# A change to a kernel

A Trainium2 kernel in raw Bass. Each change is traced through the code before it is run; then its result is given, and at the end why.

## The inputs

From the reference program:

~~~python
kernel_name = 'mk_perceiver_d2_seqx_r2_d7f2dc'
~~~

The reference program's inputs, by name, type and shape:

~~~text
x: float32 [1, 512, 512]
ctx_1024: float32 [1, 8192, 512]
mask_S2_ik0: int32 [8192]
L0_xattn_qkv_w: float32 [1536, 512]
L0_xattn_proj_w: float32 [512, 512]
L0_xattn_proj_b: float32 [512]
L0_attn_sin: float32 [2048, 32]
L0_attn_cos: float32 [2048, 32]
L0_attn_decay: float32 [16, 2, 1]
L0_attn_Wq: float32 [512, 512]
L0_attn_Wv: float32 [512, 512]
L0_attn_Wo: float32 [512, 512]
L0_attn_Wg: float32 [512, 512]
L0_attn_ln_g: float32 [512]
L0_attn_ln_b: float32 [512]
L0_ffn_w_gate: float32 [1536, 512]
L0_ffn_w_up: float32 [1536, 512]
L0_ffn_w_down: float32 [512, 1536]
L1_xattn_Wq: float32 [512, 512]
L1_xattn_Wkv: float32 [64, 512]
L1_xattn_Wc: float32 [512, 512]
L1_attn_W_in: float32 [2320, 512]
L1_attn_conv_w: float32 [1280, 4]
L1_attn_conv_b: float32 [1280]
L1_attn_dt_bias: float32 [16]
L1_attn_A_log: float32 [16]
L1_attn_D: float32 [16]
L1_attn_norm_w: float32 [1024]
L1_attn_W_out: float32 [512, 1024]
L1_ffn_w1: float32 [2048, 512]
L1_ffn_conv_w: float32 [2048, 1, 3]
L1_ffn_conv_b: float32 [2048]
L1_ffn_w2: float32 [512, 2048]
~~~

## The kernel

This version passes the check below. Parts that the changes do not touch are left out, as marked.

~~~python
from contextlib import ExitStack
import concourse.bass as bass
from concourse import mybir
F32 = mybir.dt.float32
F16 = mybir.dt.float16
BF16 = mybir.dt.bfloat16
I32 = mybir.dt.int32
U32 = mybir.dt.uint32
ALU = mybir.AluOpType
ACT = mybir.ActivationFunctionType
AX = mybir.AxisListType
RMAX = bass.bass_isa.ReduceOp.max
RADD = bass.bass_isa.ReduceOp.add
P = 128
D = 512
DT = D // P
N = 512
NT = N // P
M = 8192
MT = M // P
CH = 4
NCH = MT // CH
PAIRS = NCH // 2
EPS = 1e-5
ROUND = 12582912.0
FF0 = 1536
F0T = FF0 // P
QB = 32
ATT_H = 16
DH = D // ATT_H
SSM_H = 16
SSM_P = 64
SSM_I = SSM_H * SSM_P
SSM_N = 128
CONV = SSM_I + 2 * SSM_N
CVT = CONV // P
IT = SSM_I // P
PROJ = 2 * SSM_I + 2 * SSM_N + SSM_H
FF1 = 2048
F1T = FF1 // P
NEG = -1e30
Q_SCALE = float(D // 8) ** -0.5
def layout(v, np):
    def arr(name):
        return np.asarray(v[name])
    def blocks32(w):
        o, i = w.shape
        return w.reshape(o // QB, QB, i // P, P // QB, QB).transpose(3, 1, 2, 0, 4).reshape(P, (i // P) * o)
    def columns(x):
        return x.reshape(-1, P).T
# ... lines 51 to 54 left out
    out = {
# ... lines 56 to 68 left out
        "Wk1T": np.tile(wkv[:DH].T, (1, P // DH)), "Wv1T": wkv[DH:].T,
# ... lines 70 to 78 left out
def perceiver_kernel(nc, a, out, stages=6, first=0):
    ctx = ExitStack()
    with ctx:
        def sb(name, shape, dt):
            return ctx.enter_context(nc.sbuf_tensor(name, shape, dt))
        def sem(name):
            return ctx.enter_context(nc.semaphore(name))
        X = sb("X", [P, NT, D], F32)
        XN = sb("XN", [P, NT, D], F32)
        XT = sb("XT", [P, DT, N], F32)
        IDENT = sb("IDENT", [P, P], F32)
        ONES = sb("ONES", [P, P], F32)
        MEANW = sb("MEANW", [P, P], F32)
        UPPER = sb("UPPER", [P, P], F32)
        IDENTB = sb("IDENTB", [P, P], BF16)
        FUTUREB = sb("FUTUREB", [P, P], BF16)
        ZROW = sb("ZROW", [1, D], F16)
        MASKI = sb("MASKI", [P, MT], I32)
        MASK = sb("MASK", [P, MT], F32)
        MASKC = sb("MASKC", [P, 2, CH], F32)
        EPSC = sb("EPSC", [P, 1], F32)
        STATS = sb("STATS", [P, NT, 6], F32)
        MV = sb("MV", [P, NT, 2], F32)
        STD = sb("STD", [P, NT], F32)
        RSTD = sb("RSTD", [P, NT], F32)
        COLS = sb("COLS", [P, 64], F32)
        SM = sb("SM", [P, 64], F32)
        arena = sb("arena", [P, 178 * 256], F32)
        PS = ctx.enter_context(nc.psum_tensor("PS", [P, 8, 512], F32))
        def view(at, shape, dt=F32):
            size = 2 if dt in (F16, BF16) else 4
            n = 1
            for s in shape:
                n *= s
            v = arena[:, at // 4:(at + n * size) // 4]
            if dt != F32:
                v = v.bitcast(dt)
            if len(shape) == 1:
                return v
            if len(shape) == 2:
                return v.rearrange("p (a b) -> p a b", a=shape[0])
            return v.rearrange("p (a b c) -> p a b c", a=shape[0], b=shape[1])
        K = 1024
# ... lines 122 to 139 left out
        def settle(eng):
            eng.sem_inc(settled, 1)
        def layernorm_dve(dve, stage, link, finish=True):
            stage -= first
            if stage:
                dve.wait_ge(x_done, NT * stage)
            for t in range(NT):
                dve.bn_stats(STATS[:, t, :], X[:, t, :]).then_inc(ln_stats, 1)
            dve.wait_ge(ln_stats, NT * (stage + 1))
            for t in range(NT):
                dve.bn_aggr(MV[:, t, :], STATS[:, t, :]).then_inc(ln_var, 1)
            dve.wait_ge(ln_std, stage + 1)
            dve.reciprocal(RSTD[:, :], STD[:, :]).then_inc(ln_rstd, 1)
            dve.wait_ge(ln_rstd, stage + 1)
            for t in range(NT):
                ins = dve.tensor_scalar(XN[:, t, :], X[:, t, :], MV[:, t, 0:1], RSTD[:, t:t + 1],
                                        ALU.subtract, ALU.mult)
                if finish:
                    ins.then_inc(ln_xn, 1)
                else:
                    ins.then_inc(dve_order, 1)
                    link.add(1)
        def layernorm_act(act, stage):
            stage -= first
            act.wait_ge(ln_var, NT * (stage + 1))
            act.activation(STD[:, :], MV[:, :, 1], ACT.Sqrt, bias=EPSC[:, 0:1]).then_inc(ln_std, 1)
        def transpose_x_pe(pe, stage):
            stage -= first
            pe.wait_ge(ln_xn, NT * (stage + 1))
            for c in range(DT):
                for t in range(NT):
                    ins = pe.transpose(PS[:, c, t * P:(t + 1) * P], XN[:, t, c * P:(c + 1) * P], IDENT[:, :])
                ins.then_inc(xt_psum, 1)
        def transpose_x_act(act, stage):
            stage -= first
            for c in range(DT):
                act.wait_ge(xt_psum, DT * stage + c + 1)
                act.copy(XT[:, c, :], PS[:, c, :]).then_inc(xt_ready, 1)
        class Order:
            def __init__(self, eng, s):
                self.eng, self.s, self.n = eng, s, 0
            def add(self, n):
                self.n += n
            def __call__(self, ins):
                self.n += 1
                ins.then_inc(self.s, 1)
                self.eng.wait_ge(self.s, self.n)
            def note(self, ins):
                self.n += 1
                ins.then_inc(self.s, 1)
            def wait(self):
                self.eng.wait_ge(self.s, self.n)
        ST = view(0, [MT, N])
        CR = view(128 * K, [2, CH, 512])
        CHI = view(144 * K, [2, CH, 512], F16)
        CLO = view(152 * K, [2, CH, 512], F16)
        QHI = view(160 * K, [DT, N], F16)
        QLO = view(164 * K, [DT, N], F16)
        PHI = view(160 * K, [CH, N], F16)
        PLO = view(172 * K, [CH, N], F16)
        PSUMS = view(164 * K, [N])
        RUNMAX = view(168 * K, [N])
        COLMAX = view(170 * K, [N])
        WQ = view(0, [DT, D])
        WK = view(8 * K, [DT, D])
        WQK = view(16 * K, [DT, D])
        WVT = XN
        PROJT = XT
        O = view(0, [NT, D])
        Z = view(8 * K, [DT, D])
        BIAS = view(16 * K, [D])
# ... lines 211 to 241 left out
        BANKS = 8
        AHEAD_SPLIT = 2
        AHEAD_TILES = CH + 1
        AHEAD_BANK = BANKS
        def s0_sp(sp):
# ... lines 247 to 256 left out
            sp.dma_start(PROJT[:, :, :], a["projT0"].rearrange("(t p) c -> p t c", p=P)).then_inc(w_in[0], 16)
            sp.wait_ge(s0_hi, NCH + AHEAD_SPLIT)
            sp.wait_ge(s0_lo, NCH + AHEAD_SPLIT)
            with sp.Fori(0, PAIRS) as i:
                for b in range(2):
# ... lines 262 to 312 left out
        def s0_act(act, link):
            layernorm_act(act, 0)
            for c in range(DT):
                act.wait_ge(s0_wqk_psum, c + 1)
                act.copy(WQK[:, c, :], PS[:, 4 + c, :]).then_inc(s0_wqk, 1)
            transpose_x_act(act, 0)
            for c in range(DT):
# ... lines 320 to 327 left out
            with act.Fori(0, PAIRS) as i:
                for b in range(2):
                    c = i * 2 + b
                    for j in range(CH):
                        k = c * CH + j
                        act.wait_ge(s0_shift, k + 1)
                        act.activation(ST[:, k, :], ST[:, k, :], ACT.Exp).then_inc(s0_exp, 1)
                        act.wait_ge(s0_exp, k + 1)
                        act.wait_ge(s0_pv, k + 2)
                        settle(act)
                        act.copy(PHI[:, j, :], ST[:, k, :]).then_inc(s0_p_hi, 1)
            for c in range(DT):
                act.wait_ge(s0_z_psum, c + 1)
                act.copy(Z[:, c, :], PS[:, 4 + c, :]).then_inc(s0_z, 1)
        def s0_dve(dve, link):
            layernorm_dve(dve, 0, link)
# ... lines 344 to 350 left out
            with dve.Fori(0, PAIRS) as i:
                for b in range(2):
                    for j in range(CH):
                        k = (i * 2 + b) * CH + j
                        dve.wait_ge(s0_copied, k + 1 + AHEAD_BANK)
                        dve.wait_ge(s0_max, k + 1)
                        dve.tensor_tensor(RUNMAX, ST[:, k, :], RUNMAX, ALU.max).then_inc(s0_max, 1)
            dve.wait_ge(s0_mask, 1)
            dve.memset(PSUMS, 0.0).then_inc(s0_sum, 1)
# ... lines 360 to 388 left out
        def s0_pe(pe):
# ... lines 390 to 438 left out
            for t in range(NT):
                ins = pe.matmul(PS[:, t, :], ZROW[:, 0:P], ZROW[:, :], start=False, stop=True)
            ins.then_inc(s0_close, 1)
            pe.wait_ge(s0_sum, MT + 1)
            for t in range(NT):
                ins = pe.matmul(PS[:, 4, t:t + 1], PSUMS[:, t * P:(t + 1) * P], ONES[:, 0:1], start=True, stop=True)
            ins.then_inc(s0_den, 1)
            pe.wait_ge(w_in[0], 64)
# ... lines 447 to 458 left out
        RW = view(0, [4, DT, D])
        STATE = view(32 * K, [DT, N])
        Y = view(40 * K, [DT, N])
        GATE = view(48 * K, [DT, N])
        SQ = view(56 * K, [DT, N])
        RSTDB = view(64 * K, [N])
        LAM, LNG, LNB = SM[:, 0:DT], SM[:, DT:2 * DT], SM[:, 2 * DT:3 * DT]
# ... lines 466 to 476 left out
        def s1_sp(sp):
            sp.wait_ge(x_done, NT * (1 - first))
            for n, name in enumerate(("WvT", "WqT", "WgT", "WoT")):
                sp.dma_start(RW[:, n], a[name].rearrange("(t p) c -> p t c", p=P)).then_inc(w_in[1], 16)
            for dst, name in ((LAM, "lam"), (LNG, "lng"), (LNB, "lnb")):
                sp.dma_start(dst, a[name]).then_inc(w_in[1], 16)
        def s1_pool(pool, link):
            pass
        def s1_act(act, link):
            layernorm_act(act, 1)
            transpose_x_act(act, 1)
            for e in range(DT):
                act.wait_ge(s1_proj, 3 * e + 3)
                act.activation(GATE[:, e, :], PS[:, (3 * e + 2) % 8, :], ACT.Silu).then_inc(s1_gate, 1)
            for e in range(DT):
                act.wait_ge(s1_cent, e + 1)
                act.activation(SQ[:, e, :], Y[:, e, :], ACT.Square).then_inc(s1_sq, 1)
            act.wait_ge(s1_var, 1)
            act.activation(RSTDB, PS[:, 5, :], ACT.Sqrt, bias=EPSC[:, 0:1]).then_inc(s1_std, 1)
        def s1_dve(dve, link):
            layernorm_dve(dve, 1, link)
            dve.wait_ge(w_in[1], 7 * 16)
            for e in range(DT):
                dve.wait_ge(s1_proj, 3 * e + 1)
                dve.tensor_tensor_scan(STATE[:, e, :], LAM[:, e:e + 1].to_broadcast([P, N]), PS[:, (3 * e) % 8, :],
                                       0.0, ALU.mult, ALU.add).then_inc(s1_state, 1)
                dve.wait_ge(s1_state, e + 1)
# ... lines 504 to 510 left out
            dve.wait_ge(s1_std, 1)
            dve.reciprocal(RSTDB, RSTDB).then_inc(s1_rstd, 1)
            dve.wait_ge(s1_rstd, 1)
            dve.wait_ge(s1_gate, DT)
# ... lines 515 to 550 left out
        FW = view(0, [3, F0T * D])
        FRAW = view(72 * K, [F0T * D])
        UP = view(96 * K, [F0T, N])
        GT = view(120 * K, [F0T, N])
        SG = view(144 * K, [F0T, N])
        NBLK = F0T * D // QB
        BSC = view(168 * K, [NBLK])
        BRC = view(169 * K, [NBLK])
        UPW = FW[:, 0].rearrange("p (t o) -> p t o", t=DT)
        GTW = FW[:, 1].rearrange("p (t o) -> p t o", t=DT)
        DNW = FW[:, 2].rearrange("p (t o) -> p t o", t=F0T)
        AM = COLS[:, 8:13]
        AR = COLS[:, 16:21]
        SC = COLS[:, 24:29]
        RC = COLS[:, 32:37]
# ... lines 566 to 577 left out
        def s2_sp(sp):
            sp.wait_ge(x_done, NT * (2 - first))
            for n, name in enumerate(("upB", "gateB", "downB")):
                if n:
                    sp.wait_ge(s2_rawfree, n)
                sp.dma_start(FRAW, a[name]).then_inc(s2_raw, 16)
        def s2_pool(pool, link):
            for n in range(5):
                pool.wait_ge(s2_mag, n + 1)
                pool.partition_all_reduce(AR[:, n:n + 1], AM[:, n:n + 1], P, RMAX).then_inc(s2_all, 1)
        def s2_act(act, link):
            layernorm_act(act, 2)
            transpose_x_act(act, 2)
            for g in range(F0T):
                act.wait_ge(s2_up_psum, g + 1)
                act.copy(UP[:, g, :], PS[:, (2 * g) % 8, :]).then_inc(s2_up, 1)
            act.wait_ge(s2_gtq, 1)
            act.activation(SG, GT, ACT.Sigmoid).then_inc(s2_sig, 1)
        def s2_dve(dve, link):
            def scale_of(n, qmax):
                dve.wait_ge(s2_all, n + 1)
                link(dve.tensor_scalar(SC[:, n:n + 1], AR[:, n:n + 1], 1.0 / qmax, 1e-12, ALU.mult, ALU.max))
                link(dve.reciprocal(RC[:, n:n + 1], SC[:, n:n + 1]))
            def quantise(v, n):
                link(dve.tensor_scalar(v, v, RC[:, n:n + 1], ROUND, ALU.mult, ALU.add))
                return dve.tensor_scalar(v, v, ROUND, SC[:, n:n + 1], ALU.subtract, ALU.mult)
            def magnitude(n, v):
                dve.tensor_reduce(AM[:, n:n + 1], v, AX.XY, ALU.max, apply_absolute_value=True).then_inc(s2_mag, 1)
            def dequantise(n):
                dve.wait_ge(s2_raw, 16 * (n + 1))
                w = FRAW.rearrange("p (k s) -> p k s", s=QB)
                link(dve.tensor_reduce(BSC, w, AX.X, ALU.max, apply_absolute_value=True))
                link(dve.tensor_scalar(BSC, BSC, 1.0 / 7.0, 1e-12, ALU.mult, ALU.max))
                link(dve.reciprocal(BRC, BSC))
                link(dve.tensor_tensor(w, w, BRC.unsqueeze(2).to_broadcast([P, NBLK, QB]), ALU.mult))
                link(dve.tensor_scalar(FRAW, FRAW, ROUND, ROUND, ALU.add, ALU.subtract))
                link(dve.tensor_tensor(w, w, BSC.unsqueeze(2).to_broadcast([P, NBLK, QB]), ALU.mult))
                dve.transpose(FW[:, n, :], FRAW).then_inc(s2_w, 1)
                dve.wait_ge(s2_w, n + 1)
                dve.sem_inc(s2_rawfree, 1)
# ... lines 618 to 669 left out
                    ins = pe.matmul(PS[:, t, :], GT[:, g, t * P:(t + 1) * P], DNW[:, g, :],
                                    start=(g == 0), stop=(g == F0T - 1))
                ins.then_inc(out_psum, 1)
        WQ1 = view(0, [DT, D])
        WK1 = view(8 * K, [DT, P])
        WV1 = view(10 * K, [DT, DH])
        WC1 = view(12 * K, [DT, D])
        QS = view(20 * K, [DT, N])
        MEM = view(28 * K, [NT, D])
        MEMT = view(36 * K, [DT, N])
        MKT = view(44 * K, [N])
        MVAL = view(46 * K, [NT, DH])
        PB = view(48 * K, [4, N])
        PTB = view(56 * K, [4, NT, P])
        ATT = view(64 * K, [NT, D])
        ATTT = view(72 * K, [DT, N])
        TOP8 = view(80 * K, [2, NT, 8])
        IDX8 = view(81 * K, [2, NT, 8], U32)
        TOPV = view(82 * K, [NCH, NT])
        TOPI = view(83 * K, [NCH, NT])
        FROM_END = view(84 * K, [NCH, NT], I32)
        FROM_ENDF = view(85 * K, [NCH, NT])
        BEST = view(86 * K, [NT])
        MEMIDX = view(87 * K, [NT], U32)
        NMAX = view(88 * K, [NT * ATT_H])
        RS3 = view(89 * K, [NT, ATT_H])
        UNITS = NT * ATT_H
        LAG = 2
        s3_q_psum = sem("s3_q_psum")
        s3_q_hi = sem("s3_q_hi")
        s3_q_lo = sem("s3_q_lo")
        s3_qs = sem("s3_qs")
        s3_chunk = [sem("s3_chunk0"), sem("s3_chunk1")]
        s3_hi = sem("s3_hi")
        s3_lo = sem("s3_lo")
        s3_scores = sem("s3_scores")
        s3_max = sem("s3_max")
        s3_idx = sem("s3_idx")
        s3_iota = sem("s3_iota")
        s3_memidx = sem("s3_memidx")
        s3_mem = sem("s3_mem")
        s3_memt_psum = sem("s3_memt_psum")
        s3_memt = sem("s3_memt")
        s3_kv_psum = sem("s3_kv_psum")
        s3_kv = sem("s3_kv")
        s3_logits = sem("s3_logits")
        s3_nmax = sem("s3_nmax")
        s3_p = sem("s3_p")
        s3_pt_psum = sem("s3_pt_psum")
        s3_pt = [sem("s3_pt_even"), sem("s3_pt_odd")]
        s3_pv = sem("s3_pv")
        s3_att = sem("s3_att")
        s3_attt_psum = sem("s3_attt_psum")
        s3_attt = sem("s3_attt")
        s3_primed = sem("s3_primed")
        def s3_sp(sp):
            sp.wait_ge(x_done, NT * (3 - first))
            sp.dma_start(WQ1, a["Wq1T"].rearrange("(t p) c -> p t c", p=P)).then_inc(w_in[3], 16)
            sp.dma_start(WK1, a["Wk1T"].rearrange("(t p) c -> p t c", p=P)).then_inc(w_in[3], 16)
            sp.dma_start(WV1, a["Wv1T"].rearrange("(t p) c -> p t c", p=P)).then_inc(w_in[3], 16)
            sp.dma_start(WC1, a["Wc1T"].rearrange("(t p) c -> p t c", p=P)).then_inc(w_in[3], 16)
            sp.wait_ge(s3_primed, 1)
            with sp.Fori(0, PAIRS) as i:
                for b in range(2):
                    sp.wait_ge(s3_hi, i * 2 + b + 1)
                    sp.wait_ge(s3_lo, i * 2 + b + 1)
                    sp.dma_start(CR[:, b], a["ctxT"][i * 2 + b]).then_inc(s3_chunk[b], 16)
        def s3_pool(pool, link):
# ... lines 738 to 742 left out
            pool.wait_ge(x_done, NT * (3 - first))
            pool.iota(FROM_END, pattern=[[-CH * P, NCH], [0, NT]], base=M, channel_multiplier=0).then_inc(s3_iota, 1)
            with pool.Fori(0, PAIRS) as i:
                for b in range(2):
                    pool.wait_ge(s3_hi, i * 2 + b + 1 + AHEAD_SPLIT)
                    pool.wait_ge(s3_scores, (i * 2 + b) * CH + 1)
                    pool.tensor_tensor(CLO[:, b], CR[:, b], CHI[:, b], ALU.subtract).then_inc(s3_lo, 1)
            for t in range(NT):
                pool.wait_ge(s3_memidx, 1)
                pool.indirect_dma_start(out=MEM[:, t, :], out_offset=None, in_=a["ctx"],
                                        in_offset=bass.IndirectOffsetOnAxis(ap=MEMIDX[:, t:t + 1], axis=0)
                                        ).then_inc(s3_mem, 16)
        def s3_act(act, link):
            layernorm_act(act, 3)
            transpose_x_act(act, 3)
            for e in range(DT):
                act.wait_ge(s3_q_psum, e + 1)
                act.copy(QHI[:, e, :], PS[:, 4 + e, :]).then_inc(s3_q_hi, 1)
                act.wait_ge(s3_q_lo, e + 1)
                act.activation(QS[:, e, :], PS[:, 4 + e, :], ACT.Copy, scale=float(DH) ** -0.5).then_inc(s3_qs, 1)
            with act.Fori(0, PAIRS) as i:
                for b in range(2):
                    act.wait_ge(s3_chunk[b], i * 16 + 16)
                    act.wait_ge(s3_scores, (i * 2 + b) * CH + 1)
                    act.copy(CHI[:, b], CR[:, b]).then_inc(s3_hi, 1)
            for c in range(DT):
                act.wait_ge(s3_memt_psum, c + 1)
                act.copy(MEMT[:, c, :], PS[:, c, :]).then_inc(s3_memt, 1)
            def turn(u):
                act.wait_ge(s3_pt_psum, u + 1)
                if u >= 4:
                    act.wait_ge(s3_pv, u - 3)
                act.copy(PTB[:, u % 4].rearrange("p a b -> p (a b)"), PS[:, 4 + u % 2, :]).then_inc(s3_pt[1], 1)
            for u in range(UNITS):
                act.wait_ge(s3_nmax, u + 1)
                if u >= 4:
                    act.wait_ge(s3_pt_psum, u - 3)
                act.activation(PB[:, u % 4, :], PS[:, u % 4, :], ACT.Exp, bias=NMAX[:, u:u + 1],
                               accum_out=RS3[:, u // ATT_H, u % ATT_H:u % ATT_H + 1]).then_inc(s3_p, 1)
                if u >= LAG and (u - LAG) % 2:
                    turn(u - LAG)
            turn(UNITS - 1)
            for c in range(DT):
                act.wait_ge(s3_attt_psum, c + 1)
                act.copy(ATTT[:, c, :], PS[:, c, :]).then_inc(s3_attt, 1)
        def s3_dve(dve, link):
            layernorm_dve(dve, 3, link)
            for e in range(DT):
                dve.wait_ge(s3_q_hi, e + 1)
                dve.tensor_tensor(QLO[:, e, :], PS[:, 4 + e, :], QHI[:, e, :], ALU.subtract).then_inc(s3_q_lo, 1)
            with dve.Fori(0, PAIRS) as i:
                for b in range(2):
                    c = i * 2 + b
                    for t in range(NT):
                        dve.wait_ge(s3_scores, c * CH + t + 1 + AHEAD_TILES)
                        settle(dve)
                        dve.max(TOP8[:, b, t, :], PS[:, b * CH + t, :]).then_inc(s3_max, 1)
                    for t in range(NT):
                        dve.wait_ge(s3_max, c * CH + t + 1)
                        settle(dve)
                        dve.max_index(IDX8[:, b, t, :], TOP8[:, b, t, :], PS[:, b * CH + t, :]).then_inc(s3_idx, 1)
                    dve.tensor_copy(TOPV[:, c, :], TOP8[:, b, :, 0])
                    dve.wait_ge(s3_idx, c * CH + CH + AHEAD_BANK)
                    dve.tensor_copy(TOPI[:, c, :], IDX8[:, b, :, 0])
            dve.wait_ge(s3_iota, 1)
            link(dve.tensor_copy(FROM_ENDF, FROM_END))
            link(dve.tensor_reduce(BEST, TOPV.rearrange("p c t -> p t c"), AX.X, ALU.max))
            link(dve.tensor_tensor(TOPI, FROM_ENDF, TOPI, ALU.subtract))
            link(dve.tensor_tensor(TOPV, TOPV, BEST.unsqueeze(1).to_broadcast([P, NCH, NT]), ALU.is_equal))
            link(dve.tensor_tensor(TOPI, TOPI, TOPV, ALU.mult))
            link(dve.tensor_reduce(BEST, TOPI.rearrange("p c t -> p t c"), AX.X, ALU.max))
            dve.tensor_scalar(MEMIDX, BEST, -1.0, float(M), ALU.mult, ALU.add).then_inc(s3_memidx, 1)
            dve.wait_ge(s3_kv_psum, 2)
            dve.tensor_copy(MKT, PS[:, 4, :]).then_inc(s3_kv, 1)
            dve.tensor_copy(MVAL.rearrange("p a b -> p (a b)"), PS[:, 5, 0:NT * DH]).then_inc(s3_kv, 1)
            def turn(u):
                dve.wait_ge(s3_pt_psum, u + 1)
                if u >= 4:
                    dve.wait_ge(s3_pv, u - 3)
                dve.tensor_copy(PTB[:, u % 4].rearrange("p a b -> p (a b)"), PS[:, 4 + u % 2, :]).then_inc(s3_pt[0], 1)
            def norm(t):
                dve.wait_ge(s3_pv, ATT_H * (t + 1))
                link(dve.reciprocal(RS3[:, t, :], RS3[:, t, :]))
                dve.tensor_tensor(ATT[:, t, :].rearrange("p (h d) -> p h d", h=ATT_H),
                                  PS[:, 6 + t % 2, :].rearrange("p (h d) -> p h d", h=ATT_H),
                                  RS3[:, t, :].unsqueeze(2).to_broadcast([P, ATT_H, DH]),
                                  ALU.mult).then_inc(s3_att, 1)
            for u in range(UNITS):
                dve.wait_ge(s3_logits, u + 1)
                dve.tensor_reduce(NMAX[:, u:u + 1], PS[:, u % 4, :], AX.X, ALU.max, negate=True).then_inc(s3_nmax, 1)
                if u >= LAG and (u - LAG) % 2 == 0:
                    turn(u - LAG)
                if u >= ATT_H and u % ATT_H == 4:
                    norm(u // ATT_H - 1)
            turn(UNITS - 2)
            norm(NT - 1)
            for t in range(NT):
                dve.wait_ge(out_psum, NT * (3 - first) + t + 1)
                dve.tensor_tensor(X[:, t, :], PS[:, 4 + t, :], X[:, t, :], ALU.add).then_inc(x_done, 1)
        def s3_pe(pe):
            transpose_x_pe(pe, 3)
            pe.wait_ge(xt_ready, DT * (4 - first))
            pe.wait_ge(w_in[3], 64)
            for e in range(DT):
                for c in range(DT):
                    ins = pe.matmul(PS[:, 4 + e, :], WQ1[:, c, e * P:(e + 1) * P], XT[:, c, :],
                                    start=(c == 0), stop=(c == DT - 1))
                ins.then_inc(s3_q_psum, 1)
# ... lines 851 to 869 left out
            for c in range(DT):
                for t in range(NT):
                    ins = pe.transpose(PS[:, c, t * P:(t + 1) * P], MEM[:, t, c * P:(c + 1) * P], IDENT[:, :])
                ins.then_inc(s3_memt_psum, 1)
            pe.wait_ge(s3_memt, DT)
            for c in range(DT):
                ins = pe.matmul(PS[:, 4, :], WK1[:, c, :], MEMT[:, c, :], start=(c == 0), stop=(c == DT - 1))
            ins.then_inc(s3_kv_psum, 1)
            for t in range(NT):
                for c in range(DT):
                    ins = pe.matmul(PS[:, 5, t * DH:(t + 1) * DH], MEMT[:, c, t * P:(t + 1) * P], WV1[:, c, :],
                                    start=(c == 0), stop=(c == DT - 1))
            ins.then_inc(s3_kv_psum, 1)
            pe.wait_ge(s3_kv, 2)
            def logits(u):
                t, h = u // ATT_H, u % ATT_H
                rows = slice(DH * (h % 4), DH * (h % 4) + DH)
                if u >= 4:
                    pe.wait_ge(s3_p, u - 3)
                pe.matmul(PS[:, u % 4, :], QS[rows, h // 4, t * P:(t + 1) * P], MKT[rows, :],
                          start=True, stop=True).then_inc(s3_logits, 1)
            def turn(u):
                pe.wait_ge(s3_p, u + 1)
                if u >= 2:
                    pe.wait_ge(s3_pt[u % 2], u // 2)
                for m in range(NT):
                    ins = pe.transpose(PS[:, 4 + u % 2, m * P:(m + 1) * P], PB[:, u % 4, m * P:(m + 1) * P],
                                       IDENT[:, :])
                ins.then_inc(s3_pt_psum, 1)
            def weigh(u):
                t, h = u // ATT_H, u % ATT_H
                pe.wait_ge(s3_pt[u % 2], u // 2 + 1)
                if t >= 2:
                    pe.wait_ge(s3_att, t - 1)
                for m in range(NT):
                    ins = pe.matmul(PS[:, 6 + t % 2, h * DH:(h + 1) * DH], PTB[:, u % 4, m, :], MVAL[:, m, :],
                                    start=(m == 0), stop=(m == NT - 1))
                ins.then_inc(s3_pv, 1)
            for u in range(UNITS + LAG + 1):
                if u < UNITS:
                    logits(u)
                if LAG <= u < UNITS + LAG:
                    turn(u - LAG)
                if u > LAG:
                    weigh(u - LAG - 1)
            pe.wait_ge(s3_att, NT)
            for c in range(DT):
                for t in range(NT):
                    ins = pe.transpose(PS[:, c, t * P:(t + 1) * P], ATT[:, t, c * P:(c + 1) * P], IDENT[:, :])
                ins.then_inc(s3_attt_psum, 1)
            pe.wait_ge(s3_attt, DT)
            for t in range(NT):
                for c in range(DT):
                    ins = pe.matmul(PS[:, 4 + t, :], ATTT[:, c, t * P:(t + 1) * P], WC1[:, c, :],
                                    start=(c == 0), stop=(c == DT - 1))
                ins.then_inc(out_psum, 1)
        WIN = view(0, [DT, PROJ])
        WOUT = view(37 * K, [IT, D])
        XBC = view(53 * K, [CVT, N + 3])
        CV = view(74 * K, [CVT, N])
        ZG = view(94 * K, [NT, SSM_I])
        YS = view(110 * K, [NT, SSM_I])
        DTX = view(126 * K, [SSM_I])
        WDTX = view(130 * K, [SSM_I])
        DECAY = view(134 * K, [SSM_H, P])
        BNAT = view(142 * K, [P])
        HS = view(143 * K, [SSM_I])
        TMP = view(147 * K, [SSM_I])
        YT = view(151 * K, [IT, N])
        SMALL = 167 * K
        CONVW = view(SMALL, [CVT, 4])
        CONVB = view(SMALL + 256, [CVT])
        DTB = view(SMALL + 512, [SSM_H])
        ALOG = view(SMALL + 768, [SSM_H])
        SSMD = view(SMALL + 1024, [SSM_H])
        NORMW = view(SMALL + 1280, [IT])
        DTV = view(SMALL + 1536, [NT, SSM_H])
        DTA = view(SMALL + 1792, [NT, SSM_H])
        DTE = view(SMALL + 2048, [NT, SSM_H])
        LA = view(SMALL + 2304, [3, SSM_H])
        ELA = view(SMALL + 2560, [3, SSM_H])
        NLA = view(SMALL + 2816, [SSM_H])
        MS = view(SMALL + 3072, [NT])
        RMS = view(SMALL + 3328, [NT])
# ... lines 954 to 983 left out
        def heads(v, n=SSM_H):
            return v.rearrange("p (h c) -> p h c", h=n)
        def s4_sp(sp):
            sp.wait_ge(x_done, NT * (4 - first))
            sp.dma_start(WIN, a["WinT"].rearrange("(t p) c -> p t c", p=P)).then_inc(w_in[4], 16)
            sp.dma_start(WOUT, a["WoutT"].rearrange("(t p) c -> p t c", p=P)).then_inc(w_in[4], 16)
            for dst, name in ((CONVW, "convw"), (CONVB, "convb"), (NORMW, "normw")):
                sp.dma_start(dst, a[name]).then_inc(w_in[4], 16)
            for dst, name in ((DTB, "dtb"), (ALOG, "alog"), (SSMD, "ssmd")):
                sp.dma_start(dst, a[name].partition_broadcast(P)).then_inc(w_in[4], 16)
        def s4_pool(pool, link):
            pool.wait_ge(x_done, NT * (4 - first))
            pool.memset(XBC[:, :, 0:3], 0.0).then_inc(s4_pad, 1)
        def s4_act(act, link):
# ... lines 998 to 1000 left out
            link(act.activation(DTE, DTV, ACT.Abs))
            link(act.activation(DTE, DTE, ACT.Exp, scale=-1.0))
            link(act.activation(ALOG, ALOG, ACT.Exp))
            act.activation(DTE, DTE, ACT.Ln, bias=1.0).then_inc(s4_softplus, 1)
            for g in range(CVT + 2):
                if g < CVT:
                    act.wait_ge(s4_conv_psum, g + 1)
                    act.copy(XBC[:, g, 3:], PS[:, g % 4, :]).then_inc(s4_conv_in, 1)
                if g >= 2:
                    act.wait_ge(s4_conv, g - 1)
# ... lines 1011 to 1015 left out
            for q in range(NT):
                act.wait_ge(s4_la, q + 1)
                act.activation(ELA, LA, ACT.Exp).then_inc(s4_ela, 1)
                if q:
                    act.wait_ge(s4_intra, q)
                for h in range(SSM_H):
                    act.wait_ge(s4_decay_psum, (SSM_H * q + h) // 4 + 1)
                    ins = act.activation(DECAY[:, h, :], PS[:, 4 + h // 4, (h % 4) * P:(h % 4 + 1) * P], ACT.Exp,
                                         bias=NLA[:, h:h + 1])
                    if h % 4 == 3:
                        ins.then_inc(s4_decay, 1)
            for q in range(NT):
                act.wait_ge(s4_ys, q + 1)
                act.activation(YT[:, 0:2, :].rearrange("p a b -> p (a b)"), YS[:, q, :], ACT.Square, accum_out=MS[:, q:q + 1]).then_inc(s4_ms, 1)
                act.wait_ge(s4_ms, q + 1)
            act.activation(RMS, MS, ACT.Sqrt, scale=1.0 / SSM_I, bias=EPSC[:, 0:1]).then_inc(s4_rms, 1)
            for c in range(IT):
                act.wait_ge(s4_yt_psum, c + 1)
                act.activation(YT[:, c, :], PS[:, c % 4, :], ACT.Copy, scale=NORMW[:, c:c + 1]).then_inc(s4_yt, 1)
        def s4_dve(dve, link):
# ... lines 1036 to 1038 left out
            dve.tensor_tensor(DTV, PS[:, 6, 0:NT * SSM_H].rearrange("p (t h) -> p t h", t=NT),
                              DTB.unsqueeze(1).to_broadcast([P, NT, SSM_H]), ALU.add).then_inc(s4_dtb, 1)
            dve.wait_ge(s4_softplus, 1)
            link(dve.scalar_tensor_tensor(out=DTV, in0=DTV, scalar=0.0, in1=DTE, op0=ALU.max, op1=ALU.add))
            link(dve.tensor_scalar(ALOG, ALOG, -1.0, None, ALU.mult))
            dve.tensor_tensor(DTA, DTV, ALOG.unsqueeze(1).to_broadcast([P, NT, SSM_H]), ALU.mult).then_inc(s4_dta, 1)
            dve.wait_ge(s4_pad, 1)
            for g in range(CVT):
# ... lines 1047 to 1057 left out
            for q in range(NT):
# ... lines 1059 to 1066 left out
                xs = PS[:, 0:2, :].rearrange("p a (h c) -> p (a h) c", c=SSM_P)
                link(dve.tensor_tensor(heads(DTX), xs, DTV[:, q, :].unsqueeze(2).to_broadcast([P, SSM_H, SSM_P]),
                                       ALU.mult))
                dve.tensor_tensor(heads(YS[:, q, :]), xs, SSMD.unsqueeze(2).to_broadcast([P, SSM_H, SSM_P]),
                                  ALU.mult).then_inc(s4_read, 1)
                dve.wait_ge(s4_ela, q + 1)
                dve.tensor_tensor(heads(WDTX), heads(DTX), ELA[:, 1, :].unsqueeze(2).to_broadcast([P, SSM_H, SSM_P]),
                                  ALU.mult).then_inc(s4_wdtx, 1)
                for g in range(4):
                    dve.wait_ge(s4_decay, 4 * q + g + 1)
                    dve.tensor_tensor(DECAY[:, 4 * g:4 * g + 4, :], DECAY[:, 4 * g:4 * g + 4, :],
                                      PS[:, 3, 0:P].unsqueeze(1).to_broadcast([P, 4, P]), ALU.mult).then_inc(s4_mix, 1)
                dve.wait_ge(s4_read, q + 1)
                dve.wait_ge(s4_intra, q + 1)
                link(dve.tensor_tensor(YS[:, q, :], PS[:, 0:2, :].rearrange("p a b -> p (a b)"), YS[:, q, :], ALU.add))
                if q:
                    dve.wait_ge(s4_inter, q)
                    link(dve.tensor_tensor(heads(TMP), PS[:, 4:6, :].rearrange("p a (h c) -> p (a h) c", c=SSM_P),
                                           ELA[:, 0, :].unsqueeze(2).to_broadcast([P, SSM_H, SSM_P]), ALU.mult))
                    link(dve.tensor_tensor(YS[:, q, :], YS[:, q, :], TMP, ALU.add))
                dve.wait_ge(s4_z, 2 * q + 2)
                dve.tensor_tensor(YS[:, q, :], YS[:, q, :], ZG[:, q, :], ALU.mult).then_inc(s4_ys, 1)
                dve.wait_ge(s4_hs, q + 1)
                link(dve.tensor_tensor(heads(HS), heads(HS), ELA[:, 2, :].unsqueeze(2).to_broadcast([P, SSM_H, SSM_P]),
                                       ALU.mult))
                dve.wait_ge(s4_state, q + 1)
                dve.tensor_tensor(HS, HS, PS[:, 6:8, :].rearrange("p a b -> p (a b)"), ALU.add).then_inc(s4_hs, 1)
            dve.wait_ge(s4_rms, 1)
            link(dve.reciprocal(RMS, RMS))
            for q in range(NT):
                dve.tensor_scalar(YS[:, q, :], YS[:, q, :], RMS[:, q:q + 1], None, ALU.mult).then_inc(s4_yn, 1)
# ... lines 1098 to 1100 left out
        def s4_pe(pe):
# ... lines 1102 to 1127 left out
            for q in range(NT):
# ... lines 1129 to 1132 left out
                for c in range(IT):
                    pe.transpose(PS[:, c // 4, (c % 4) * P:(c % 4 + 1) * P], CV[:, c, cols], IDENT[:, :])
                pe.transpose(PS[:, 2, 0:P], CV[:, IT, cols], IDENT[:, :])
                pe.matmul(PS[:, 2, P:P + SSM_H], UPPER[:, :], DTA[:, q, :], start=True, stop=True)
                pe.matmul(PS[:, 2, P + SSM_H:P + 2 * SSM_H], ONES[:, :], DTA[:, q, :], start=True, stop=True)
                pe.matmul(PS[:, 3, 0:P], CV[:, IT, cols], CV[:, IT + 1, cols], start=True, stop=True).then_inc(s4_small, 1)
                for g in range(4):
                    for h in range(4):
                        at = PS[:, 4 + g, h * P:(h + 1) * P]
                        pe.matmul(at, IDENTB[:, :], FUTUREB[:, :], start=True, stop=False)
                        ins = pe.matmul(at, DTA[:, q, 4 * g + h:4 * g + h + 1].to_broadcast([P, P]), UPPER[:, :],
                                        start=False, stop=True)
                    ins.then_inc(s4_decay_psum, 1)
                pe.wait_ge(s4_read, q + 1)
                for h in range(SSM_H):
                    pe.wait_ge(s4_mix, 4 * q + h // 4 + 1)
                    ins = pe.matmul(PS[:, h // 8, (h % 8) * SSM_P:(h % 8 + 1) * SSM_P], DECAY[:, h, :],
                                    DTX[:, h * SSM_P:(h + 1) * SSM_P], start=True, stop=True)
                ins.then_inc(s4_intra, 1)
                if q:
                    for half in range(2):
                        ins = pe.matmul(PS[:, 4 + half, :], CV[:, IT + 1, cols], HS[:, half * 512:(half + 1) * 512],
                                        start=True, stop=True)
                    ins.then_inc(s4_inter, 1)
                pe.wait_ge(s4_wdtx, q + 1)
                for half in range(2):
                    ins = pe.matmul(PS[:, 6 + half, :], BNAT, WDTX[:, half * 512:(half + 1) * 512], start=True, stop=True)
                ins.then_inc(s4_state, 1)
            pe.wait_ge(s4_yn, NT)
            pe.wait_ge(s4_hs, NT + 1)
            for c in range(IT):
                if c >= 4:
                    pe.wait_ge(s4_yt, c - 3)
                for t in range(NT):
                    ins = pe.transpose(PS[:, c % 4, t * P:(t + 1) * P], YS[:, t, c * P:(c + 1) * P], IDENT[:, :])
                ins.then_inc(s4_yt_psum, 1)
            pe.wait_ge(s4_yt, IT)
# ... lines 1170 to 1178 left out
        XQT = view(96 * K, [DT, N], BF16)
        HT = view(104 * K, [F1T, N + 2])
        CO = view(0, [F1T, N])
        HQ = view(32 * K, [F1T, N], BF16)
        ROWSC = view(137 * K, [N])
        AMX = view(139 * K, [N])
        AMB = view(141 * K, [N])
        HSC = view(143 * K, [N])
        FCW = view(145 * K, [F1T, 3])
        FCB = view(146 * K, [F1T])
        HABS = view(147 * K, [2, N])
        XCL = COLS[:, 0:4]
        XSC = COLS[:, 4:8]
        XINV = COLS[:, 8:12]
        WSUM = COLS[:, 12:14]
        WALL = COLS[:, 14:16]
        WMEAN = COLS[:, 16:18]
        WREC = COLS[:, 18:20]
        OSC = COLS[:, 20:24]
# ... lines 1198 to 1214 left out
        def s5_sp(sp):
            sp.wait_ge(x_done, NT * (5 - first))
            sp.dma_start(W1F, a["w1T"].rearrange("(t p) c -> p t c", p=P)).then_inc(w_in[5], 16)
            sp.dma_start(W2F, a["w2T"].rearrange("(t p) c -> p t c", p=P)).then_inc(w_in[5], 16)
            sp.dma_start(FCW, a["fconvw"]).then_inc(w_in[5], 16)
            sp.dma_start(FCB, a["fconvb"]).then_inc(w_in[5], 16)
        def s5_pool(pool, link):
            pool.wait_ge(x_done, NT * (5 - first))
            pool.memset(HT[:, :, 0:1], 0.0)
            pool.memset(HT[:, :, N + 1:N + 2], 0.0).then_inc(s5_pad, 1)
            pool.wait_ge(s5_abs, 2)
            pool.partition_all_reduce(WALL, WSUM, P, RADD).then_inc(s5_wall, 1)
            pool.wait_ge(s5_mag, F1T + 1)
            pool.partition_all_reduce(AMB, AMX, P, RMAX).then_inc(s5_amb, 1)
        def s5_act(act, link):
            layernorm_act(act, 5)
            act.wait_ge(w_in[5], 64)
            for n, (w, junk) in enumerate(((W1F, W1B), (W2F, W2B))):
                act.activation(junk, w, ACT.Abs, accum_out=WSUM[:, n:n + 1]).then_inc(s5_abs, 1)
            for c in range(DT):
                act.wait_ge(xt_psum, DT * (5 - first) + c + 1)
                act.copy(XQT[:, c, :], PS[:, c, :]).then_inc(xt_ready, 1)
            for g in range(F1T):
                act.wait_ge(s5_conv, g + 1)
# ... lines 1239 to 1243 left out
        def s5_dve(dve, link):
# ... lines 1245 to 1267 left out
            def magnitude(g):
                dve.wait_ge(s5_habs, g + 1)
                dve.wait_ge(s5_mag, g + 1)
                dve.tensor_tensor(AMX, HABS[:, g % 2, :], AMX, ALU.max).then_inc(s5_mag, 1)
            for g in range(F1T):
                dve.wait_ge(s5_h_psum, g + 1)
# ... lines 1274 to 1283 left out
            dve.wait_ge(s5_amb, 1)
            dve.tensor_scalar(AMB, AMB, 1e-5, None, ALU.max).then_inc(s5_amb2, 1)
            dve.wait_ge(s5_amb2, 1)
            link(dve.reciprocal(HSC, AMB))
# ... lines 1288 to 1325 left out
        SP_PARTS = [s0_sp, s1_sp, s2_sp, s3_sp, s4_sp, s5_sp]
        POOL_PARTS = [s0_pool, s1_pool, s2_pool, s3_pool, s4_pool, s5_pool]
        ACT_PARTS = [s0_act, s1_act, s2_act, s3_act, s4_act, s5_act]
        DVE_PARTS = [s0_dve, s1_dve, s2_dve, s3_dve, s4_dve, s5_dve]
        PE_PARTS = [s0_pe, s1_pe, s2_pe, s3_pe, s4_pe, s5_pe]
# ... lines 1331 to 1333 left out
        def _(sp):
            sp.dma_start(X[:, :, :], a["x"].rearrange("(t p) c -> p t c", p=P)).then_inc(x_in, 16)
            for part in SP_PARTS[first:stages]:
                part(sp)
            sp.wait_ge(x_done, NT * (stages - first))
            sp.dma_start(out.rearrange("(t p) c -> p t c", p=P), X[:, :, :]).then_inc(out_done, 16)
            sp.wait_ge(out_done, 16)
        @block.gpsimd
        def _(pool):
            link = Order(pool, pool_order)
            setup_pool(pool, link)
            for part in POOL_PARTS[first:stages]:
                part(pool, link)
        @block.scalar
        def _(act):
            link = Order(act, act_order)
            act.wait_ge(const_ready, 1)
            for part in ACT_PARTS[first:stages]:
                part(act, link)
        @block.vector
        def _(dve):
            link = Order(dve, dve_order)
            dve.wait_ge(x_in, 16)
            dve.wait_ge(const_ready, 1)
            for part in DVE_PARTS[first:stages]:
                part(dve, link)
        @block.tensor
        def _(pe):
            pe.wait_ge(const_ready, 1)
            for part in PE_PARTS[first:stages]:
                part(pe)
def kernel(**inputs):
# ... lines 1366 to 1371 left out
    for name, value in layout(inputs, np).items():
        value = np.ascontiguousarray(value)
        arrays[f"in_{name}"] = value
        aps[name] = nc.dram_tensor(f"in_{name}", value.shape, mb.dt.from_np(value.dtype), kind="ExternalInput").ap()
    out = nc.dram_tensor("out_latents", (N, D), F32, kind="ExternalOutput").ap()
# ... lines 1377 to 1380 left out
~~~

## The check

Each version is built for the chip and then run in the instruction-level simulator with its race detector on. The run must end, and the outputs must be finite and agree with the reference within bounds. A version can fail by a data race, a semaphore race, a deadlock, NaN or inf, wrong values, a read of memory that it has not written, or a refusal by the build. The simulator fills memory that was never written with NaN and refuses most reads of bytes that still belong to an earlier tile. The race detector takes semaphore waits and drains, with what follows from them, as order. Queue order serves between TensorE's matmuls and transposes, except in the row-tile case below; on another engine it does not order a compute instruction's write after an earlier compute instruction's read, whatever the distance. It also counts as data races, when nothing orders them, two engines on one PSUM bank and 32-partition quadrant, reads included; two matmuls from different row tiles of one tiling mode into one bank and quadrant; and two Pool instructions in which different Q7 cores both read or both write the same 16 partitions, the cores being counted from each operand's start partition. A wait on an engine's compute instruction covers its earlier compute instructions. Most reads of SBUF or PSUM bytes last written under another tensor's name are refused, padding included.

## Change 1, to the kernel above

~~~diff
--- before.py
+++ after.py
@@ -679,22 +679,21 @@
         MEMT = view(36 * K, [DT, N])
         MKT = view(44 * K, [N])
         MVAL = view(46 * K, [NT, DH])
-        PB = view(48 * K, [4, N])
-        PTB = view(56 * K, [4, NT, P])
-        ATT = view(64 * K, [NT, D])
-        ATTT = view(72 * K, [DT, N])
-        TOP8 = view(80 * K, [2, NT, 8])
-        IDX8 = view(81 * K, [2, NT, 8], U32)
-        TOPV = view(82 * K, [NCH, NT])
-        TOPI = view(83 * K, [NCH, NT])
-        FROM_END = view(84 * K, [NCH, NT], I32)
-        FROM_ENDF = view(85 * K, [NCH, NT])
-        BEST = view(86 * K, [NT])
-        MEMIDX = view(87 * K, [NT], U32)
-        NMAX = view(88 * K, [NT * ATT_H])
-        RS3 = view(89 * K, [NT, ATT_H])
+        PB = view(48 * K, [6, N])
+        PTB = view(60 * K, [2, NT, N])
+        ATTT = view(76 * K, [DT, N])
+        TOP8 = view(84 * K, [2, NT, 8])
+        IDX8 = view(85 * K, [2, NT, 8], U32)
+        TOPV = view(86 * K, [NCH, NT])
+        TOPI = view(87 * K, [NCH, NT])
+        FROM_END = view(88 * K, [NCH, NT], I32)
+        FROM_ENDF = view(89 * K, [NCH, NT])
+        BEST = view(90 * K, [NT])
+        MEMIDX = view(91 * K, [NT], U32)
+        NMAX = view(92 * K, [NT * ATT_H])
+        RS3 = view(93 * K, [NT * ATT_H])
         UNITS = NT * ATT_H
-        LAG = 2
+        LAG = 4
         s3_q_psum = sem("s3_q_psum")
         s3_q_hi = sem("s3_q_hi")
         s3_q_lo = sem("s3_q_lo")
@@ -718,8 +717,8 @@
         s3_pt_psum = sem("s3_pt_psum")
         s3_pt = [sem("s3_pt_even"), sem("s3_pt_odd")]
         s3_pv = sem("s3_pv")
-        s3_att = sem("s3_att")
-        s3_attt_psum = sem("s3_attt_psum")
+        s3_rs = sem("s3_rs")
+        s3_pn = sem("s3_pn")
         s3_attt = sem("s3_attt")
         s3_primed = sem("s3_primed")
         def s3_sp(sp):
@@ -752,6 +751,10 @@
                 pool.indirect_dma_start(out=MEM[:, t, :], out_offset=None, in_=a["ctx"],
                                         in_offset=bass.IndirectOffsetOnAxis(ap=MEMIDX[:, t:t + 1], axis=0)
                                         ).then_inc(s3_mem, 16)
+            for u in range(UNITS):
+                pool.wait_ge(s3_rs, u + 1)
+                pool.tensor_scalar(PB[:, u % 6, :], PB[:, u % 6, :], RS3[:, u:u + 1], 1.0,
+                                   ALU.mult, ALU.mult).then_inc(s3_pn, 1)
         def s3_act(act, link):
             layernorm_act(act, 3)
             transpose_x_act(act, 3)
@@ -769,22 +772,27 @@
                 act.wait_ge(s3_memt_psum, c + 1)
                 act.copy(MEMT[:, c, :], PS[:, c, :]).then_inc(s3_memt, 1)
             def turn(u):
+                h, t = u // NT, u % NT
                 act.wait_ge(s3_pt_psum, u + 1)
-                if u >= 4:
-                    act.wait_ge(s3_pv, u - 3)
-                act.copy(PTB[:, u % 4].rearrange("p a b -> p (a b)"), PS[:, 4 + u % 2, :]).then_inc(s3_pt[1], 1)
-            for u in range(UNITS):
-                act.wait_ge(s3_nmax, u + 1)
-                if u >= 4:
-                    act.wait_ge(s3_pt_psum, u - 3)
-                act.activation(PB[:, u % 4, :], PS[:, u % 4, :], ACT.Exp, bias=NMAX[:, u:u + 1],
-                               accum_out=RS3[:, u // ATT_H, u % ATT_H:u % ATT_H + 1]).then_inc(s3_p, 1)
+                if h >= 2:
+                    act.wait_ge(s3_pv, h - 1)
+                act.copy(PTB[:, h % 2, :, t * P:(t + 1) * P],
+                         PS[:, 4 + u % 2, :].rearrange("p (m l) -> p m l", m=NT)).then_inc(s3_pt[1], 1)
+            for u in range(UNITS + LAG):
+                if u < UNITS:
+                    act.wait_ge(s3_nmax, u + 1)
+                    if u >= 6:
+                        act.wait_ge(s3_pt_psum, u - 5)
+                    act.activation(PB[:, u % 6, :], PS[:, u % 4, :], ACT.Exp, bias=NMAX[:, u:u + 1],
+                                   accum_out=RS3[:, u:u + 1]).then_inc(s3_p, 1)
                 if u >= LAG and (u - LAG) % 2:
                     turn(u - LAG)
-            turn(UNITS - 1)
-            for c in range(DT):
-                act.wait_ge(s3_attt_psum, c + 1)
-                act.copy(ATTT[:, c, :], PS[:, c, :]).then_inc(s3_attt, 1)
+                if u >= LAG + 3 and (u - LAG - 3) % 16 == 15:
+                    g = (u - LAG - 3) // 16
+                    act.wait_ge(s3_pv, 4 * (g + 1))
+                    act.copy(ATTT[:, g, :], PS[:, 6 + g % 2, :]).then_inc(s3_attt, 1)
+            act.wait_ge(s3_pv, ATT_H)
+            act.copy(ATTT[:, DT - 1, :], PS[:, 6 + (DT - 1) % 2, :]).then_inc(s3_attt, 1)
         def s3_dve(dve, link):
             layernorm_dve(dve, 3, link)
             for e in range(DT):
@@ -816,26 +824,22 @@
             dve.tensor_copy(MKT, PS[:, 4, :]).then_inc(s3_kv, 1)
             dve.tensor_copy(MVAL.rearrange("p a b -> p (a b)"), PS[:, 5, 0:NT * DH]).then_inc(s3_kv, 1)
             def turn(u):
+                h, t = u // NT, u % NT
                 dve.wait_ge(s3_pt_psum, u + 1)
-                if u >= 4:
-                    dve.wait_ge(s3_pv, u - 3)
-                dve.tensor_copy(PTB[:, u % 4].rearrange("p a b -> p (a b)"), PS[:, 4 + u % 2, :]).then_inc(s3_pt[0], 1)
-            def norm(t):
-                dve.wait_ge(s3_pv, ATT_H * (t + 1))
-                link(dve.reciprocal(RS3[:, t, :], RS3[:, t, :]))
-                dve.tensor_tensor(ATT[:, t, :].rearrange("p (h d) -> p h d", h=ATT_H),
-                                  PS[:, 6 + t % 2, :].rearrange("p (h d) -> p h d", h=ATT_H),
-                                  RS3[:, t, :].unsqueeze(2).to_broadcast([P, ATT_H, DH]),
-                                  ALU.mult).then_inc(s3_att, 1)
-            for u in range(UNITS):
-                dve.wait_ge(s3_logits, u + 1)
-                dve.tensor_reduce(NMAX[:, u:u + 1], PS[:, u % 4, :], AX.X, ALU.max, negate=True).then_inc(s3_nmax, 1)
+                if h >= 2:
+                    dve.wait_ge(s3_pv, h - 1)
+                dve.tensor_copy(PTB[:, h % 2, :, t * P:(t + 1) * P],
+                                PS[:, 4 + u % 2, :].rearrange("p (m l) -> p m l", m=NT)).then_inc(s3_pt[0], 1)
+            for u in range(UNITS + LAG):
+                if u < UNITS:
+                    dve.wait_ge(s3_logits, u + 1)
+                    dve.tensor_reduce(NMAX[:, u:u + 1], PS[:, u % 4, :], AX.X, ALU.max,
+                                      negate=True).then_inc(s3_nmax, 1)
+                if 1 <= u <= UNITS:
+                    dve.wait_ge(s3_p, u)
+                    dve.reciprocal(RS3[:, u - 1:u], RS3[:, u - 1:u]).then_inc(s3_rs, 1)
                 if u >= LAG and (u - LAG) % 2 == 0:
                     turn(u - LAG)
-                if u >= ATT_H and u % ATT_H == 4:
-                    norm(u // ATT_H - 1)
-            turn(UNITS - 2)
-            norm(NT - 1)
             for t in range(NT):
                 dve.wait_ge(out_psum, NT * (3 - first) + t + 1)
                 dve.tensor_tensor(X[:, t, :], PS[:, 4 + t, :], X[:, t, :], ALU.add).then_inc(x_done, 1)
@@ -882,41 +886,37 @@
             ins.then_inc(s3_kv_psum, 1)
             pe.wait_ge(s3_kv, 2)
             def logits(u):
-                t, h = u // ATT_H, u % ATT_H
+                h, t = u // NT, u % NT
                 rows = slice(DH * (h % 4), DH * (h % 4) + DH)
                 if u >= 4:
                     pe.wait_ge(s3_p, u - 3)
                 pe.matmul(PS[:, u % 4, :], QS[rows, h // 4, t * P:(t + 1) * P], MKT[rows, :],
                           start=True, stop=True).then_inc(s3_logits, 1)
             def turn(u):
-                pe.wait_ge(s3_p, u + 1)
+                pe.wait_ge(s3_pn, u + 1)
                 if u >= 2:
                     pe.wait_ge(s3_pt[u % 2], u // 2)
                 for m in range(NT):
-                    ins = pe.transpose(PS[:, 4 + u % 2, m * P:(m + 1) * P], PB[:, u % 4, m * P:(m + 1) * P],
+                    ins = pe.transpose(PS[:, 4 + u % 2, m * P:(m + 1) * P], PB[:, u % 6, m * P:(m + 1) * P],
                                        IDENT[:, :])
                 ins.then_inc(s3_pt_psum, 1)
-            def weigh(u):
-                t, h = u // ATT_H, u % ATT_H
-                pe.wait_ge(s3_pt[u % 2], u // 2 + 1)
-                if t >= 2:
-                    pe.wait_ge(s3_att, t - 1)
+            def weigh(h):
+                pe.wait_ge(s3_pt[0], 2 * h + 2)
+                pe.wait_ge(s3_pt[1], 2 * h + 2)
+                if h >= 8:
+                    pe.wait_ge(s3_attt, h // 4 - 1)
                 for m in range(NT):
-                    ins = pe.matmul(PS[:, 6 + t % 2, h * DH:(h + 1) * DH], PTB[:, u % 4, m, :], MVAL[:, m, :],
-                                    start=(m == 0), stop=(m == NT - 1))
+                    ins = pe.matmul(PS[DH * (h % 4):DH * (h % 4) + DH, 6 + (h // 4) % 2, :], MVAL[:, m, :],
+                                    PTB[:, h % 2, m, :], start=(m == 0), stop=(m == NT - 1))
                 ins.then_inc(s3_pv, 1)
-            for u in range(UNITS + LAG + 1):
+            for u in range(UNITS + LAG + 2):
                 if u < UNITS:
                     logits(u)
                 if LAG <= u < UNITS + LAG:
                     turn(u - LAG)
-                if u > LAG:
-                    weigh(u - LAG - 1)
-            pe.wait_ge(s3_att, NT)
-            for c in range(DT):
-                for t in range(NT):
-                    ins = pe.transpose(PS[:, c, t * P:(t + 1) * P], ATT[:, t, c * P:(c + 1) * P], IDENT[:, :])
-                ins.then_inc(s3_attt_psum, 1)
+                if u >= LAG + 2 and (u - LAG - 2) % NT == NT - 1:
+                    weigh((u - LAG - 2) // NT)
+            weigh(ATT_H - 1)
             pe.wait_ge(s3_attt, DT)
             for t in range(NT):
                 for c in range(DT):
~~~

### Trace

1. The diff, hunk by hunk:
 - Views: `PB` 6 slots at 48K, `PTB` `[2, NT, N]` at 60K, `ATT` removed, `ATTT` at 76K, small tiles at 84K to 93K, `RS3` flat, `LAG = 4`.
 - Semaphores: `s3_att` and `s3_attt_psum` go, `s3_rs` and `s3_pn` come.
 - Pool: 64 in-place scalings of `PB` by `RS3`.
 - ACT: head-major `turn`, `PB` slot `u % 6`, four copies of banks 6/7 into `ATTT`.
 - DVE: head-major `turn`, a reciprocal per unit, `norm` removed.
 - PE: `logits` and `turn` head-major, `weigh(h)` writes 32 partitions of bank 6 or 7, final ATT transposes removed, loop end `UNITS + LAG + 2`, then a separate `weigh(ATT_H - 1)`.

2. Space. `PB` 6·2K = 12K covers 48K–60K. `PTB` 2·4·512·4 = 16K covers 60K–76K. `ATTT` 8K covers 76K–84K. `TOP8`, `IDX8`, `TOPV`, `TOPI`, `FROM_END` take 256 bytes each, `RS3` 256 bytes at 93K. Nothing reaches `CR` at 128K. The pool's iota at 88K comes after `pool.wait_ge(x_done, NT * (3 - first))`. No overlap results.

3. Does the logits bank survive the new order? Unit u is h = u//4, t = u%4, bank u%4. Units 0 and 4 now use row tiles 0 and 32 in bank 0. Before `logits(4)`, `pe.wait_ge(s3_p, 1)` requires exp(0), which followed `s3_nmax` and `s3_logits` for unit 0. The two row tiles are therefore semaphore-ordered, and the DVE and ACT reads of the bank are over. Middle: `logits(40)` waits `s3_p` 37, exp(36). Last: `logits(63)` waits 60, exp(59). This holds.

4. `PB` slots. exp(6) reuses slot 0 after `s3_pt_psum` ≥ 1, so transpose of unit 0 is complete. That transpose waited `s3_pn` ≥ 1, so the Pool scaling is complete too. exp(63) waits 58, unit 57, slot 3, the same slot. Pool scaling u waits `s3_rs` u+1; DVE's reciprocal of column u ran after `dve.wait_ge(s3_p, u)` at iteration u+1, meaning value u+1 for that column. `PB` and `RS3` are written before each read. Both Pool operands are SBUF and start at partition 0, so each core stays on its own partitions.

5. Transposes and `PTB`. `turn(2)` on PE waits `s3_pt[0]` ≥ 1, unit 0's copy out of bank 4. `turn(63)` waits `s3_pt[1]` ≥ 31, unit 61. Copies of h = 2 wait `s3_pv` ≥ 1, weigh(0), before overwriting `PTB[:, 0]`; h = 15 waits 14, weigh(13). Each `PTB[:, h % 2, m, t*P...]` receives keys on partitions and queries along the free axis, which fits contraction with `MVAL[:, m, :]`. The four t copies fill all 512 columns, closed by both counts ≥ 2h+2 in `weigh`.

6. Is the output quadrant legal? Starts are 0, 32, 64, 96 with 32 columns of weights and 512 fp32 outputs, one bank. The Trainium skill's PSUM page says `first_mm` clears only the bank in the quadrants written, so heads 0–3 do not disturb one another in bank 6. Partition (h%4)·32+d in chunk h//4 is feature h·32+d, matching `ATTT[:, c, ...]` against `WC1[:, c, :]`.

7. Progress. PE iteration u needs exp(u-4) and `s3_pn` u-3. DVE iteration u-3 supplies the reciprocal of unit u-4, before its blocking `turn`. weigh(0) at PE iteration 9 needs unit 3's copy, ACT iteration 7. weigh(8) at iteration 41 waits `s3_attt` ≥ 1, supplied at ACT iteration 22, whose own wait is weigh(3) at PE iteration 21. weigh(12) at 57 waits 2, supplied at 38. No cycle appears.

8. ACT's `ATTT` copies: (u-7)%16 == 15 gives u = 22, 38, 54 within 0..67, so g = 0, 1, 2. The one after the loop handles g = 3. Four increments meet `pe.wait_ge(s3_attt, DT)`.

9. Does the PE loop likewise leave one head for after it? The condition is `u >= LAG + 2 and (u - LAG - 2) % NT == NT - 1`, i.e. (u-6)%4 == 3: u = 9, 13, ..., 65, 69. `range(UNITS + LAG + 2)` is range(70), whose last u is 69. There (69-6)//4 = 15, so the loop already issues weigh(15). The line `weigh(ATT_H - 1)` after it issues weigh(15) again. PE thus issues 17 weighs and `s3_pv` ends at 17.

10. Effect of the second weigh(15). Its waits are `s3_pt[0]` ≥ 32, `s3_pt[1]` ≥ 32 and `s3_attt` ≥ 15//4-1 = 2, all already required by the first. It writes `PS[96:128, 7, :]` with `start=(m == 0)`, four matmuls. ACT meanwhile executes `act.wait_ge(s3_pv, ATT_H)`, value 16, reached when the first weigh(15) completes, and then `act.copy(ATTT[:, DT - 1, :], PS[:, 6 + (DT - 1) % 2, :])`, reading bank 7 over all 128 partitions.

11. Could any line order those? The next PE wait is `pe.wait_ge(s3_attt, DT)`, placed after the duplicate. ACT never waits for 17. The read of bank 7, quadrant 96–127, and the duplicate PE writes are unordered both ways. The Trainium skill's PSUM page says TensorE writing and ScalarE reading one bank and quadrant together is a collision. The identical recomputation does not excuse it.

12. Remaining places. The final projection writes banks 4–7 after `s3_attt` ≥ 4; banks 4 and 5 were drained by the `s3_pt` counts of 32. `s3_pv` is incremented by PE alone in order, and 17 breaks no later threshold, so no semaphore race or hang follows. The omitted part of `s3_pe` lies before these lines and cannot order them.

13. Forecast: index arithmetic and slot reuse hold, values would be right if the duplicate did not collide, and the build has no evident objection. The fault present on every schedule is the unordered pair on PSUM bank 7 between the duplicate weigh(15) and ACT's last `ATTT` copy. A data race is expected to be reported first.

Verdict before the run: it fails with a data race (chance of passing: 4 in 100).

### Result

The version failed with a data race.

~~~text
PsumBankConflict: PSUM bank conflict (core 0): Activation READ(PS) and the earlier PE WRITE(PS) both use PSUM bank 7, partitions 96-127, and nothing orders them: the earlier instruction is PE instruction #3100 and engine Activation is only synchronized with PE instructions through #3096.
Prior Instruction I-4813 :  PE Matmult out=[dt.float32@PS_set+396800:[[4096, 32], [1, 512]]] in=[dt.float32@arena_set+18944:[[45568, 128], [1, 512]], dt.float32@arena_set+11872:[[45568, 128], [1, 32]]] start_tensor_calc=False stop_tensor_calc=True tile_size=(128, 32) tile_position=(0, 96)  update:S[s3_pv]++1
Current Instruction I-1253 : ACT TensorCopy wait:S[s3_pv]>=16 out=[dt.float32@arena_set+20992:[[45568, 128], [1, 512]]] in=[dt.float32@PS_set+3584:[[4096, 128], [1, 512]]]  update:S[s3_attt]++1
~~~

## Trying a fix

Steps 9 to 11 found it: PE instruction #3100, with `tile_position=(0, 96)`, is the duplicate weigh(15)'s last matmul. ACT's `s3_pv>=16` covers PE only through #3096, the first weigh(15). Deleting the call after the loop leaves bank 7 unwritten until `s3_attt` reaches 4.

~~~diff
--- before.py
+++ after.py
@@ -917,5 +917,4 @@
                 if u >= LAG + 2 and (u - LAG - 2) % NT == NT - 1:
                     weigh((u - LAG - 2) // NT)
-            weigh(ATT_H - 1)
             pe.wait_ge(s3_attt, DT)
             for t in range(NT):
~~~

`range(70)` issues weigh(0) to weigh(15) once each, so `s3_pv` ends at 16, exactly what ACT's last copy awaits. The projection's next write to bank 7 waits for that copy through `s3_attt` at 4. Both `s3_pt` counts still reach 32, so no wait loses its supplier. The remaining risk is a fault hidden in the Pool scaling or the 32-column output; slots, operand starts and quadrants recount cleanly. Chance of passing: 90 in 100.

The patched version passed the check.

By the printed loop each head is now weighed once, and the pass bears out that the last `ATTT` copy is ordered against PE's writes. The deletion cures the fault, adds no wait, and takes back nothing of the change but the second call. The printed PE lines show no other call to mend. The rest of the rewrite passed only as a whole, in the simulator; the patched version was not run on a chip.

## Why change 1 failed

The rule is the check's, and the Trainium skill's PSUM page agrees: two engines may not touch one bank and quadrant unordered, reads included. Before the change `weigh` ran only inside the loop, once per unit, and `norm` waited for all the weighs of its tile before reading the bank. By that page a chip on which the two overlap raises `PSUM_COLLISION`, and the ScalarE read can return wrong data.

The trace in hindsight. Steps 9 to 11 decided it, and both runs bear them out: the failing run named the pair they predicted, and removing the second call was enough. Step 12 leaned on the left-out part of `s3_pe` only to say that it comes earlier. The patched version keeps every other line of the change, and the check reported no further fault.

To carry over. When a software-pipelined loop's bound changes and a tail call follows it, evaluate the loop's last trip: a unit issued twice can write its output again after the count that the reader waits for, and that second write then needs an order of its own against the read.
